# A change to a kernel

A Trainium2 kernel in raw Bass. Each change is traced through the code before it is run; then its result is given, and at the end why.

## The inputs

From the reference program:

~~~python
kernel_name = 'mk_conv_attn_hybrid_d2_conv_nchw128_4fc5e9'
~~~

The reference program's inputs, by name, type and shape:

~~~text
x: float32 [4, 128, 64, 64]
L0_conv_w1: float32 [64, 128]
L0_conv_b1: float32 [64]
L0_conv_a1: float32 []
L0_conv_w2: float32 [64, 128]
L0_conv_b2: float32 [64]
L0_conv_a2: float32 []
L0_conv_wa: float32 [128, 128]
L0_conv_ba: float32 [128]
L0_conv_aa: float32 []
L1_ffn_W: float32 [128, 128]
L1_ffn_V: float32 [128, 128]
L1_ffn_gamma: float32 [128]
L1_ffn_beta: float32 [128]
~~~

## The kernel

This version passes the check below. Parts that the changes do not touch are left out, as marked.

~~~python
import concourse.bass as bass
from concourse import mybir
from contextlib import ExitStack
from math import log
F32 = mybir.dt.float32
F16 = mybir.dt.float16
I32 = mybir.dt.int32
ACT = mybir.ActivationFunctionType
ALU = mybir.AluOpType
AX = mybir.AxisListType
def hybrid_kernel(nc, x, w1, b1, a1, w2, b2, a2, wa, ba, aa, W, V, gamma, beta, out):
    B, C, T = x.shape
    CH = w1.shape[0]
    BLK = 512
    NB = T // BLK
# ... lines 16 to 22 left out
    LEN = 16
    CHUNKS = T // LEN
    WARM = 12
    COLS = B * CHUNKS
# ... lines 27 to 30 left out
    with ExitStack() as ctx:
        def sb(name, shape, dt=F32):
            return ctx.enter_context(nc.sbuf_tensor(name, shape, dt))
        def signal(name):
            return ctx.enter_context(nc.semaphore(name))
        X = sb("X", [C, B * T])
        REG = sb("REG", [C, 32768])
        def f32(at, n):
            return REG[:, at:at + n]
        def f16(at, n):
            return REG[:, at:at + n // 2].bitcast(F16)
        SET = 12288
# ... lines 43 to 48 left out
        u_hi = [f16(0, T), f16(16384, T)]
        u_lo = [f16(2048, T), f16(18432, T)]
        t_hi = [f16(8192, T), f16(20480, T)]
        t_lo = [f16(10240, T), f16(22528, T)]
        WORK = 2 * SET
        p_hi = [f16(WORK + 512 * j, 1024) for j in range(4)]
        p_lo = [f16(WORK + 2048 + 512 * j, 1024) for j in range(2)]
        p_full = [f32(WORK + 3072 + 1024 * j, 1024) for j in range(2)]
        sum_run, sum_end = f32(WORK + 5120, 1024), f32(WORK + 6144, BLK)
        o_copy, o_norm = f32(WORK + 7168, BLK), f32(WORK + 7680, BLK)
        pos = [[f32(WORK + 1536 * h + 512 * j, BLK) for j in range(3)] for h in range(2)]
        neg = [f32(WORK + 3072 + 512 * j, BLK) for j in range(3)]
        hi_tmp = f16(WORK + 4608, BLK)
        WX_SLOT = [1, 3, 0, 2]
        wx = f32(0, B * T)
        ys = f32(B * T, B * T).rearrange("p (s c) -> p s c", c=COLS)
        w_t = sb("w_t", [C, 5, C])
        w_in = f32(WORK + 5120, 5 * C).rearrange("p (j c) -> p j c", c=C)
        w1_t, w2_t, wa_t, W_t, V_t = [w_t[:, j, :] for j in range(5)]
        ident = sb("ident", [C, C])
        ident16 = sb("ident16", [C, C], F16)
        group_mean = sb("group_mean", [C, C])
        scratch = sb("scratch", [C, 4, BLK])
        ones = sb("ones", [C, C])
        zero = sb("zero", [C, 1])
        ba_row = sb("ba_row", [1, C])
        a_row = sb("a_row", [1, 4])
        bias12 = sb("bias12", [C, 2])
        neg_a = sb("neg_a", [C, 4])
        lift = sb("lift", [C, 2])
        gb = sb("gb", [C, 2])
        gn_st = sb("gn_st", [C, NB, 6])
        gn_mv = sb("gn_mv", [C, 2])
        gn_ms = sb("gn_ms", [C, 2])
        gn_w = sb("gn_w", [C, 5])
# ... lines 84 to 92 stand in the diff
        tile_max = scratch[:, 3, 16:20]
        m_hi = scratch[0:4, 3, 64:128].bitcast(F16)
        m_lo = scratch[0:4, 3, 128:192].bitcast(F16)
# ... lines 96 to 104 stand in the diff
        PS = ctx.enter_context(nc.psum_tensor("PS", [C, 8 * BLK], F32))
        def bank(j, n=1):
            return PS[:, j * BLK:(j + n) * BLK]
# ... lines 108 to 147 left out
        sums_ready = signal("sums_ready")
        inv_ready = signal("inv_ready")
        inv_turned = signal("inv_turned")
        inv_hi_made = signal("inv_hi_made")
        inv_split = signal("inv_split")
        inv_spread = signal("inv_spread")
# ... lines 154 to 161 stand in the diff
        lane_back = [signal(f"lane_back{l}") for l in lanes]
        lane_copied = [signal(f"lane_copied{l}") for l in lanes]
        lane_done = [signal(f"lane_done{l}") for l in lanes]
        lane_stored = [signal(f"lane_stored{l}") for l in lanes]
# ... lines 166 to 170 left out
        z_ready = [signal(f"z_ready{g}") for g in range(NG)]
        y_ready = [signal(f"y_ready{g}") for g in range(NG)]
        start_set = signal("start_set")
# ... lines 174 to 180 stand in the diff
        out_v = out.rearrange("b c t -> c b t")
        def cols(b, q):
            return bass.ds(b * T + q * BLK, BLK)
        def blk(q):
            return bass.ds(q * BLK, BLK)
        wx_steps = wx.rearrange("p (n s) -> p n s", s=LEN)
# ... lines 187 to 200 stand in the diff
            block, unit = (ib + 1, p + 8) if p < 8 else (ib + 2, p - 8)
            if isinstance(block, int) and block >= NB:
# ... lines 203 to 206 left out
        def wx_cols(b, q):
            return bass.ds(WX_SLOT[b] * T + q * BLK, BLK)
        def after(m):
            return 6 if m < B else 7
        def before(m, ib):
            return (m, ib - 1) if not isinstance(ib, int) or ib else (m - 1, NB - 1)
        SEQ = CHUNKS - 1
        def state(s):
# ... lines 215 to 220 stand in the diff
        def _(sp):
            for b in range(B):
                sp.dma_start(X[:, b * T:(b + 1) * T], x[b]).then_inc(x_loaded[b], 16)
                if b == 0:
                    for half in range(2):
                        rows = slice(CH * half, CH * half + CH)
                        sp.dma_start(w_in[rows, 0, :], w1).then_inc(w_loaded, 16)
                        sp.dma_start(w_in[rows, 1, :], w2).then_inc(w_loaded, 16)
                        sp.dma_start(bias12[rows, 0:1], b1).then_inc(w_loaded, 16)
                        sp.dma_start(bias12[rows, 1:2], b2).then_inc(w_loaded, 16)
                    for j, w in enumerate((wa, W, V)):
                        sp.dma_start(w_in[:, 2 + j, :], w).then_inc(w_loaded, 16)
                    sp.dma_start(gb[:, 0:1], gamma).then_inc(w_loaded, 16)
                    sp.dma_start(gb[:, 1:2], beta).then_inc(w_loaded, 16)
                    sp.dma_start(ba_row[:, :], ba).then_inc(w_loaded, 16)
                    for j, a in enumerate((a1, a2, aa)):
                        sp.dma_start(a_row[0:1, j:j + 1], a).then_inc(w_loaded, 16)
            for b in range(B):
                with sp.Fori(0, NB) as ib:
                    for row, part in ((CH, m_hi), (CH + 1, m_lo)):
                        if row == CH:
                            sp.wait_ge(m_ready, b * NB + ib + 1)
# ... lines 243 to 249 stand in the diff
        @block.tensor
        def _(pe):
            pe.sem_inc(proj_done, 1)
            pe.sem_inc(pv_done, 3)
# ... lines 254 to 345 left out
            def column_sums(m, ib, others=()):
                nb = m * NB + ib
                pe.wait_ge(sums_folded, nb + 1)
                pe.wait_ge(o_normed, nb + 1)
                for sem, events in others:
                    pe.wait_ge(sem, events)
                if m < B:
                    for t in range(4):
                        last = nc.tensor.matmul(small_bank[:, t:t + 1], sum_end[:, t * 128:(t + 1) * 128],
                                                ones[:, 0:1], start=True, stop=True)
                else:
                    last = nc.tensor.matmul(small_bank, ones[:, :], sum_end, start=True, stop=True)
                last.then_inc(sums_ready, 1)
# ... lines 359 to 369 left out
            def lane_turn(l, x_q, j, staged):
                if staged:
                    pe.wait_ge(lane_staged[l], j + 1)
                pe.wait_ge(lane_stored[l], j)
                for t in range(4):
                    last = nc.tensor.transpose(bank(lane_bank[l])[:, t * 128:(t + 1) * 128],
                                               x_q[:, t * 128:(t + 1) * 128], ident[:, :])
                last.then_inc(lane_turned[l], 1)
            def lane_return(l, j):
                pe.wait_ge(lane_normed[l], j + 1)
                for t in range(4):
                    last = nc.tensor.transpose(bank(lane_bank[l])[:, t * 128:(t + 1) * 128],
                                               lane_t[l][:, t * 128:(t + 1) * 128], ident[:, :])
                last.then_inc(lane_back[l], 1)
            def lane_product(l, kind, b, q, j):
                if kind == "tokens":
                    pe.wait_ge(t_lo_ready, j + 1)
                    turned = bank(lane_bank[l]).bitcast(F16)
                    for part, src in enumerate((t_hi, t_lo)):
                        for t in range(4):
                            last = nc.tensor.transpose(turned[:, part * BLK + t * 128:part * BLK + (t + 1) * 128],
                                                       src[b % 2][:, bass.ds(q * BLK + t * 128, 128)],
                                                       ident16[:, :])
                else:
                    pe.wait_ge(lane_copied[l], ffn_job(l, j) + 1)
                    last = nc.tensor.matmul(bank(lane_bank[l]), W_t, lane_x[l], start=True, stop=True)
                last.then_inc(lane_done[l], 1)
            def attend(m, follows):
                def body(ib):
                    has_before = follows or not isinstance(ib, int) or ib > 0
                    resumes = m + 1 < B and isinstance(ib, int) and ib == PAUSE
                    pm, pb = before(m, ib)
                    nb = m * NB + ib
                    chained = m < B - 1 or m == B - 1 and not (isinstance(ib, int) and ib == NB - 1)
# ... lines 404 to 412 stand in the diff
                        if unit:
                            max_scores(*unit)
                        if p >= 2:
                            weigh(m, ib, p - 2)
                        elif has_before and not resumes:
                            weigh(pm, pb, NP + p - 2)
                        if has_before:
                            if p == after(m):
                                column_sums(pm, pb, others)
                            if p == after(m) + 2 and pm < B:
                                turn_inverse(pm, pb)
                            if p == after(m) + 4 and pm < B:
                                spread_inverse(pm, pb)
                        norms_next = m + 1 < B and isinstance(ib, int) and ib == 0
# ... lines 427 to 444 stand in the diff
                if m < B:
                    with pe.Fori(1, PAUSE) as ib:
                        body(ib)
                    if m + 1 < B:
                        weigh(m, PAUSE - 1, NP - 2)
                        weigh(m, PAUSE - 1, NP - 1)
                        prepare(m + 1)
# ... lines 452 to 458 stand in the diff
                weigh(m, NB - 1, NP - 1)
                column_sums(m, NB - 1)
            gn_group(0)
            prepare(0)
            for v in range(LEAD):
                max_scores(0, v // 16, v % 16)
                if v == 17:
                    turn_max(0)
            for m in range(2 * B):
                if m >= B:
                    pe.wait_ge(lane_stored[0], (m - B + 1) * NB)
# ... lines 470 to 482 stand in the diff
                    gs = slice(g * GC, (g + 1) * GC)
                    prev = state(s - 1)[:, gs]
# ... lines 485 to 493 left out
            DONE = WARM + LEN
            with pe.If(far > 0):
                with pe.Fori(0, SEQ) as k:
                    for s in range(LEN):
                        prev = seq_cols(ys, (s - 1) % LEN, k + (1 if s else 0))
                        pe.wait_ge(y_ready[0], DONE + k * LEN + s)
# ... lines 500 to 502 left out
        def _(act):
            act.sem_inc(relu_done, 1)
            act.sem_inc(full_ready, 1)
# ... lines 506 to 511 left out
            def prepare(b):
# ... lines 513 to 524 left out
                def pair(i):
                    for h in range(2):
# ... lines 527 to 534 left out
                        if not isinstance(q, int) or q:
# ... lines 536 to 539 left out
                                                        bias=bias_s[:, 2 + j:3 + j] if j < 2 else 0.0)
                        last.then_inc(relu_done, 1)
                pair(0)
# ... lines 543 to 550 stand in the diff
                act.wait_ge(lane_normed[l], j + 1)
                nc.scalar.activation(t_hi[b % 2][:, blk(q)], lane_t[l], ACT.Copy).then_inc(t_hi_ready, 1)
            def lane_copy(l, j):
                act.wait_ge(lane_back[l], ffn_job(l, j) + 1)
                nc.scalar.activation(lane_x[l], bank(lane_bank[l]), ACT.Copy).then_inc(lane_copied[l], 1)
            def lane_store(l, kind, b, q, j):
                act.wait_ge(lane_done[l], j + 1)
                if kind == "tokens":
                    turned = bank(lane_bank[l]).bitcast(F16)
                    nc.scalar.activation(u_hi[b % 2][:, blk(q)], turned[:, 0:BLK], ACT.Copy)
                    last = nc.scalar.activation(u_lo[b % 2][:, blk(q)], turned[:, BLK:2 * BLK], ACT.Copy)
                else:
                    last = nc.scalar.activation(wx[:, wx_cols(b, q)], bank(lane_bank[l]), ACT.Copy)
                last.then_inc(lane_stored[l], 1)
            def copy_out(m, ib):
                nb = m * NB + ib
                act.wait_ge(pv_done, (nb + 1) * 16 + 3)
                act.wait_ge(o_normed, nb + 1)
                nc.scalar.activation(o_copy, o_bank, ACT.Copy).then_inc(o_copied, 1)
            def attend(m, follows):
                scale = 1.0 if m < B else C ** -0.5
                bias = lift[:, 0:1] if m < B else lift[:, 1:2]
                def body(ib):
                    has_before = follows or not isinstance(ib, int) or ib > 0
                    for p in range(NP):
                        n = m * 128 + ib * 16 + p
                        src = bank(p % 2 * 2, 2)
                        act.wait_ge(scores_ready, n + 1)
                        act.wait_ge(pv_done, n)
                        nc.scalar.activation(p_hi[p % 4], src, ACT.Exp, bias=bias, scale=scale) \
                            .then_inc(hi_ready, 1)
                        act.wait_ge(lo_ready, n)
                        act.wait_ge(sum_added, n)
                        nc.scalar.activation(p_full[p % 2], src, ACT.Exp, bias=bias, scale=scale) \
# ... lines 585 to 600 stand in the diff
                        body(ib)
                    if m + 1 < B:
                        prepare(m + 1)
# ... lines 604 to 620 stand in the diff
                for g in range(NG):
                    gs = slice(g * GC, (g + 1) * GC)
                    dst = state(s)[:, gs]
# ... lines 624 to 627 left out
            DONE = WARM + LEN
            with act.If(far > 0):
                with act.Fori(0, SEQ) as k:
                    for s in range(LEN):
                        act.wait_ge(z_ready[0], DONE + k * LEN + s + 1)
                        nc.scalar.activation(seq_cols(ys, s, k + 1), z_buf[:, 0:B].rearrange("p (b o) -> p b o", o=1),
                                             ACT.Sigmoid, bias=shift).then_inc(y_ready[0], 1)
        @block.vector
        def _(dve):
            dve.sem_inc(lo_ready, 1)
            dve.sem_inc(o_normed, 1)
            dve.sem_inc(query_split, 2)
            dve.sem_inc(act_done, 1)
            dve.sem_inc(key_split, 1)
            steps = [0]
            def link(ins):
                ins.then_inc(dve_step, 1)
                steps[0] += 1
                dve.wait_ge(dve_step, steps[0])
            def rsqrt(src, v, y, w, after_each, guess=True, rounds=3):
                if guess:
                    after_each(nc.vector.tensor_scalar(v, src, 1e-5, None, ALU.add))
                    after_each(nc.vector.tensor_scalar(w.bitcast(I32), v.bitcast(I32), 1, None,
                                                       ALU.logical_shift_right))
                    after_each(nc.vector.tensor_scalar(y.bitcast(I32), w.bitcast(I32), -1.0, GUESS,
                                                       ALU.mult, ALU.add))
                for _ in range(rounds):
                    after_each(nc.vector.tensor_tensor(w, y, y, ALU.mult))
                    after_each(nc.vector.scalar_tensor_tensor(out=w, in0=w, scalar=-0.5, in1=v, op0=ALU.mult,
                                                              op1=ALU.mult))
                    after_each(nc.vector.scalar_tensor_tensor(out=y, in0=w, scalar=1.5, in1=y, op0=ALU.add,
                                                              op1=ALU.mult))
            def gn_count(b, q):
                nc.vector.bn_stats(gn_st[:, q, :], X[:, b * T + q * BLK:b * T + (q + 1) * BLK]).then_inc(gn_counted, 1)
            def gn_channels(b):
                dve.wait_ge(gn_counted, (b + 1) * NB)
                link(nc.vector.bn_aggr(gn_mv[:, :], gn_st[:, :, :].rearrange("p q s -> p (q s)")))
                mean, var = gn_mv[:, 0:1], gn_mv[:, 1:2]
                nc.vector.tensor_copy(gn_ms[:, 0:1], mean)
                link(nc.vector.tensor_tensor(gn_w[:, 2:3], mean, mean, ALU.mult))
                nc.vector.tensor_tensor(gn_ms[:, 1:2], var, gn_w[:, 2:3], ALU.add).then_inc(gn_sums, 1)
            def gn_scale(b):
                dve.wait_ge(gn_mean, b + 1)
                link(nc.vector.tensor_copy(gn_ms[:, :], small_bank[:, 0:2]))
                link(nc.vector.tensor_tensor(gn_w[:, 2:3], gn_ms[:, 0:1], gn_ms[:, 0:1], ALU.mult))
                link(nc.vector.tensor_tensor(gn_w[:, 0:1], gn_ms[:, 1:2], gn_w[:, 2:3], ALU.subtract))
                rsqrt(gn_w[:, 0:1], gn_w[:, 0:1], gn_w[:, 1:2], gn_w[:, 2:3], link)
# ... lines 675 to 678 left out
            def gn_bias(b):
                dve.wait_ge(gn_shift, b + 1)
                link(nc.vector.tensor_tensor(bias_s[:, 0:2], bias12[:, :], small_bank[:, 0:2], ALU.add))
                nc.vector.tensor_scalar(bias_s[:, 2:4], bias_s[:, 0:2], -1.0, None, ALU.mult)
                nc.vector.tensor_tensor(ba_s, ba_row[0:1, :], small_bank[0:1, 128:256], ALU.add) \
                    .then_inc(gn_done, 1)
            def prepare(b):
# ... lines 686 to 691 left out
                def split_query(q, h):
                    dve.wait_ge(query_copied, b * NB + q + 1)
                    nc.vector.tensor_tensor(query_b[s][0:CH, blk(q)], pos[h][0][0:CH, :], query_a[s][0:CH, blk(q)],
                                            ALU.subtract).then_inc(query_split, 1)
                def pair(i):
# ... lines 697 to 709 stand in the diff
                        nc.vector.tensor_copy(key_a[s][0:CH, blk(q)], key[0:CH, :])
                        nc.vector.tensor_copy(hi_tmp[CH:C, :], key[CH:C, :]).then_inc(key_copied, 1)
# ... lines 712 to 715 left out
                with dve.Fori(1, NB // 2) as i:
                    pair(i)
                split_query(NB - 1, 1)
            def reduce_max(b, ib, p):
# ... lines 720 to 723 left out
                nc.vector.reduce_max(part_max[:, p:p + 1], mx_bank, AX.X).then_inc(mx_read, 1)
            def find_max(g):
                dve.wait_ge(mx_read, (g + 1) * 16)
                dve.wait_ge(max_turned, g)
                nc.vector.tensor_reduce(tile_max, part_max.rearrange("p (t k) -> p t k", k=4),
                                        AX.X, ALU.max).then_inc(max_found, 1)
# ... lines 730 to 747 left out
            def split_inverse(m, ib):
                nb = m * NB + ib
                turned = small_bank[0:4, 0:128]
                dve.wait_ge(inv_turned, nb + 1)
                nc.vector.tensor_scalar(inv_hi, turned, INV, None, ALU.mult).then_inc(inv_hi_made, 1)
                dve.wait_ge(inv_hi_made, nb + 1)
                nc.vector.scalar_tensor_tensor(out=inv_lo, in0=turned, scalar=INV, in1=inv_hi,
                                               op0=ALU.mult, op1=ALU.subtract).then_inc(inv_split, 1)
            def normalise(m, ib):
                nb = m * NB + ib
                dve.wait_ge(inv_spread, nb + 1)
                dve.wait_ge(o_copied, nb + 1)
                dve.wait_ge(x_updated, nb)
                nc.vector.scalar_tensor_tensor(out=o_norm, in0=small_bank, scalar=1.0 / INV, in1=o_copy,
                                               op0=ALU.mult, op1=ALU.mult).then_inc(o_normed, 1)
            def invert_half(m, ib, half):
                nb = m * NB + ib
                hs = slice(half * HALF, (half + 1) * HALF)
                dve.wait_ge(sums_ready, nb + 1)
                dve.wait_ge(x_updated, nb)
                nc.vector.reciprocal(o_norm[:, hs], small_bank[:, hs]).then_inc(inv_made, 1)
            def weight(m, ib):
                nb = m * NB + ib
                dve.wait_ge(inv_made, 2 * (nb - B * NB) + 2)
                dve.wait_ge(o_copied, nb + 1)
                nc.vector.tensor_tensor(o_norm, o_norm, o_copy, ALU.mult).then_inc(o_normed, 1)
            def lane_stats(l, j, done):
                dve.wait_ge(lane_turned[l], j + 1)
                for t in range(4):
                    last = nc.vector.bn_stats(lane_st[:, 4 * l + t, :], bank(lane_bank[l])[:, t * 128:(t + 1) * 128])
                last.then_inc(lane_step[l], 1)
                dve.wait_ge(lane_step[l], done + 1)
                nc.vector.tensor_copy(lane_w[:, 2, 4 * l:4 * l + 4], lane_st[:, 4 * l:4 * l + 4, 1])
                for t in range(4):
                    last = nc.vector.bn_aggr(lane_mv[:, 4 * l + t, :], lane_st[:, 4 * l + t, :])
                last.then_inc(lane_step[l], 1)
                dve.wait_ge(lane_step[l], done + 2)
            def lane_rsqrt(l, j, part):
                done = [2 + 6 * part]
                def after_each(ins):
                    ins.then_inc(lane_step[l], 1)
                    done[0] += 1
                    dve.wait_ge(lane_step[l], j * STEPS + done[0])
# ... lines 791 to 794 left out
            def lane_norm(l, j):
                for t in range(4):
                    ts, k = slice(t * 128, (t + 1) * 128), 4 * l + t
                    last = nc.vector.tensor_scalar(lane_t[l][:, ts], bank(lane_bank[l])[:, ts], lane_mv[:, k, 0:1],
                                                   lane_w[:, 1, k:k + 1], ALU.subtract, ALU.mult)
                last.then_inc(lane_normed[l], 1)
            def lane_lo(l, b, q, j):
                dve.wait_ge(t_hi_ready, j + 1)
                nc.vector.tensor_tensor(t_lo[b % 2][:, blk(q)], lane_t[l], t_hi[b % 2][:, blk(q)], ALU.subtract) \
                    .then_inc(t_lo_ready, 1)
            def lane_count(l, b, q, j):
                dve.wait_ge(lane_stored[l], j + 1)
                nc.vector.bn_stats(bn_st[:, bass.ds(b * NB + q, 1), :], wx[:, wx_cols(b, q)]).then_inc(wx_counted, 1)
            def attend(m, follows):
                def body(ib):
                    has_before = follows or not isinstance(ib, int) or ib > 0
                    chained = m < B - 1 or m == B - 1 and not (isinstance(ib, int) and ib == NB - 1)
                    norms_next = m + 1 < B and isinstance(ib, int) and ib == 0
                    for p in range(NP):
# ... lines 814 to 823 left out
                        if has_before:
# ... lines 825 to 832 left out
                            else:
                                if p in (after(m), after(m) + 1):
# ... lines 835 to 842 stand in the diff
                                lane_rsqrt(l, j, 0)
                            if p == 4 + 6 * l:
                                lane_rsqrt(l, j, 1)
# ... lines 846 to 854 stand in the diff
                            if p == 2:
                                dve.wait_ge(x_loaded[m + 1], 16)
# ... lines 857 to 862 left out
                body(0)
                if m < B:
                    with dve.Fori(1, PAUSE) as ib:
                        body(ib)
                    if m + 1 < B:
                        prepare(m + 1)
# ... lines 869 to 875 stand in the diff
                invert_half(m, NB - 1, 1)
                weight(m, NB - 1)
# ... lines 878 to 882 left out
                if v == 17:
                    split_max(0)
# ... lines 885 to 899 stand in the diff
            link(nc.vector.tensor_tensor(bn_mv[:, 4:5], bn_mv[:, 3:4], gb[:, 0:1], ALU.mult))
            link(nc.vector.tensor_tensor(bn_mv[:, 6:7], bn_mv[:, 0:1], bn_mv[:, 4:5], ALU.mult))
# ... lines 902 to 904 left out
            def batch_cols(g, s):
                if s >= WARM:
                    return wx_steps[:, g * GC:(g + 1) * GC, s - WARM], 0
                return wx_steps[:, g * GC:(g + 1) * GC - 1, LEN - WARM + s], 1
            for s in range(WARM + LEN):
                for g in range(NG):
                    src, skip = batch_cols(g, s)
                    z = z_buf[:, g * GC + skip:(g + 1) * GC]
                    if s == 0:
                        if g == 0:
                            link(nc.vector.memset(z_buf, 0.0))
                        nc.vector.tensor_scalar(z, src, gain, None, ALU.mult).then_inc(z_ready[g], 1)
                    else:
                        dve.wait_ge(vy_ready[g], s)
                        nc.vector.scalar_tensor_tensor(out=z, in0=src, scalar=gain,
                                                       in1=bank(g)[:, skip:GC], op0=ALU.mult,
                                                       op1=ALU.add).then_inc(z_ready[g], 1)
# ... lines 922 to 926 left out
            for g in range(NG):
                dve.wait_ge(y_ready[g], WARM + LEN)
            dve.wait_ge(start_set, 1)
            began = y_began.rearrange("p (b k) -> p b k", b=B)[:, :, 1:CHUNKS]
            ended = ys[:, LEN - 1, :].rearrange("p (b k) -> p b k", b=B)[:, :, 0:CHUNKS - 1]
            diff = z_buf[:, 0:B * (CHUNKS - 1)].rearrange("p (b k) -> p b k", b=B)
            link(nc.vector.tensor_tensor(diff, began, ended, ALU.subtract))
            link(nc.vector.tensor_tensor(diff, diff, diff, ALU.mult))
            link(nc.vector.tensor_scalar(diff, diff, CLOSE * CLOSE, None, ALU.is_le))
            nc.vector.tensor_reduce(gap[:, 0:1], diff, AX.XY, ALU.min).then_inc(gap_ready, 1)
            dve.wait_ge(gap_max, 1)
            link(nc.vector.tensor_reduce(gap[0:1, 1:2], small_bank[0:1, 0:128], AX.X, ALU.min))
            nc.vector.tensor_scalar(flag[0:1, 0:1], gap[0:1, 1:2], -1.0, 1.0, ALU.mult, ALU.add) \
# ... lines 940 to 942 left out
            DONE = WARM + LEN
            with dve.If(far > 0):
                with dve.Fori(0, SEQ) as k:
                    for s in range(LEN):
                        dve.wait_ge(vy_ready[0], DONE - 1 + k * LEN + s + 1)
                        src = wx_steps[:, :, s].rearrange("p (b k) -> p b k", b=B)[:, :, bass.ds(k + 1, 1)]
                        nc.vector.scalar_tensor_tensor(
                            out=z_buf[:, 0:B].rearrange("p (b o) -> p b o", o=1), in0=src, scalar=gain,
# ... lines 951 to 960 stand in the diff
            pool.sem_inc(sum_added, 1)
            pool.sem_inc(value_split, 2)
            made = [0]
            def link(ins):
                ins.then_inc(pool_step, 1)
                made[0] += 1
                pool.wait_ge(pool_step, made[0])
# ... lines 968 to 972 left out
            link(nc.gpsimd.memset(group_mean[:, :], 1.0 / GROUP))
            for s in range(2):
                link(nc.gpsimd.memset(key_b[s][CH:CH + 2, :], MROW))
# ... lines 976 to 978 left out
            link(nc.gpsimd.affine_select(out=gm, in_=gm, compare_op=ALU.is_ge, fill=0.0, base=0,
                                         pattern=[[-GROUP, C // GROUP], [0, GROUP]], channel_multiplier=1))
            link(nc.gpsimd.affine_select(out=gm, in_=gm, compare_op=ALU.is_ge, fill=0.0, base=GROUP - 1,
# ... lines 982 to 985 left out
            def prepare(b):
                s = b % 2
                with pool.Fori(0, NB // 2) as i:
                    for h in range(2):
# ... lines 990 to 992 left out
                        nc.gpsimd.tensor_tensor(value_hi[s][:, q], pos[h][2], zeros(C, BLK), ALU.add) \
# ... lines 994 to 998 left out
            def update(m, ib):
                nb = m * NB + ib
                pool.wait_ge(o_normed, nb + 2)
                x_b = X[:, cols(m % B, ib)]
                nc.gpsimd.tensor_tensor(x_b, x_b, o_norm, ALU.add).then_inc(x_updated, 1)
            def attend(m, follows):
                def body(ib):
                    has_before = follows or not isinstance(ib, int) or ib > 0
                    for p in range(NP):
                        nb = m * NB + ib
                        n = nb * 16 + p
                        full = p_full[p % 2]
                        pool.wait_ge(full_ready, n + 2)
                        pool.wait_ge(sum_added, n + 1)
                        if p == 0:
                            pool.wait_ge(sums_folded, nb)
                        if p == 0:
                            last = nc.gpsimd.tensor_tensor(sum_run, full, zeros(C, 1024), ALU.add)
                        else:
                            last = nc.gpsimd.tensor_tensor(sum_run, sum_run, full, ALU.add)
                        last.then_inc(sum_added, 1)
                        if p == NP - 1:
                            pool.wait_ge(sum_added, n + 2)
                            pool.wait_ge(sums_ready, nb)
                            nc.gpsimd.tensor_tensor(sum_end, sum_run[:, 0:BLK], sum_run[:, BLK:2 * BLK], ALU.add) \
                                .then_inc(sums_folded, 1)
                        if p == after(m) + 5 and has_before:
                            update(*before(m, ib))
                body(0)
                if m < B:
                    with pool.Fori(1, PAUSE) as ib:
                        body(ib)
                    if m + 1 < B:
                        prepare(m + 1)
                    body(PAUSE)
                    body(PAUSE + 1)
                else:
                    with pool.Fori(1, NB) as ib:
                        body(ib)
            prepare(0)
# ... lines 1039 to 1044 stand in the diff
    import numpy as _np
    import concourse.bacc as _bacc
    from concourse import mybir as _mybir
# ... lines 1048 to 1052 left out
    for name in _INS:
# ... lines 1054 to 1056 left out
        elif a.ndim < 2:
            a = a.reshape(-1, 1)
        arrays[f"in_{name}"] = a
        args.append(nc.dram_tensor(f"in_{name}", a.shape, _mybir.dt.from_np(a.dtype), kind="ExternalInput").ap())
    args.append(nc.dram_tensor("out_0", (n, c, h * w), _mybir.dt.float32, kind="ExternalOutput").ap())
# ... lines 1062 to 1064 left out
~~~

## The check

Each version is built for the chip and then run in the instruction-level simulator with its race detector on. The run must end, and the outputs must be finite and agree with the reference within bounds. A version can fail by a data race, a semaphore race, a deadlock, NaN or inf, wrong values, a read of memory that it has not written, or a refusal by the build. The simulator fills memory that was never written with NaN and refuses most reads of bytes that still belong to an earlier tile. The race detector takes semaphore waits and drains, with what follows from them, as order. Queue order serves between TensorE's matmuls and transposes, except in the row-tile case below; on another engine it does not order a compute instruction's write after an earlier compute instruction's read, whatever the distance. It also counts as data races, when nothing orders them, two engines on one PSUM bank and 32-partition quadrant, reads included; two matmuls from different row tiles of one tiling mode into one bank and quadrant; and two Pool instructions in which different Q7 cores both read or both write the same 16 partitions, the cores being counted from each operand's start partition. A wait on an engine's compute instruction covers its earlier compute instructions. Most reads of SBUF or PSUM bytes last written under another tensor's name are refused, padding included.

## Change 1, to the kernel above

~~~diff
--- before.py
+++ after.py
@@ -84,9 +84,9 @@
         w_s = scratch[:, 1, 0:3 * C].rearrange("p (j c) -> p j c", c=C)
         bias_s = sb("bias_s", [C, 4])
         ba_s = scratch[0:1, 1, 3 * C:4 * C]
-        lane_st = sb("lane_st", [C, 16, 6])
-        lane_mv = sb("lane_mv", [C, 16, 2])
-        lane_w = sb("lane_w", [C, 3, 16])
+        lane_st = sb("lane_st", [C, 8, 6])
+        lane_mv = sb("lane_mv", [C, 8, 2])
+        lane_w = sb("lane_w", [C, 3, 8])
         bn_st = sb("bn_st", [C, B * NB, 6])
         bn_mv = sb("bn_mv", [C, 10])
         part_max = scratch[:, 3, 0:16]
@@ -96,9 +96,9 @@
         inv_sum = scratch[:, 3, 20:24]
         inv_hi = scratch[0:4, 3, 192:256].bitcast(F16)
         inv_lo = scratch[0:4, 3, 256:320].bitcast(F16)
-        lane_bank = (7, 6, 0, 1)
-        lane_x = [scratch[:, 0, :], scratch[:, 1, :], f32(WORK, BLK), f32(WORK + 512, BLK)]
-        lane_t = [scratch[:, 2, :], scratch[:, 3, :], f32(WORK + 1024, BLK), f32(WORK + 1536, BLK)]
+        lane_bank = (7, 6)
+        lane_x = [scratch[:, 0, :], scratch[:, 1, :]]
+        lane_t = [scratch[:, 2, :], scratch[:, 3, :]]
         y_began, z_buf = [scratch[:, 2 * j:2 * j + 2, :].rearrange("p a c -> p (a c)") for j in range(2)]
         gap = sb("gap", [C, 4])
         flag = sb("flag", [1, 1], I32)
@@ -154,8 +154,8 @@
         inv_made = signal("inv_made")
         o_normed = signal("o_normed")
         x_updated = signal("x_updated")
-        lanes = range(4)
-        lane_staged = [signal(f"lane_staged{l}") for l in range(2)]
+        lanes = range(2)
+        lane_staged = [signal(f"lane_staged{l}") for l in lanes]
         lane_turned = [signal(f"lane_turned{l}") for l in lanes]
         lane_step = [signal(f"lane_step{l}") for l in lanes]
         lane_normed = [signal(f"lane_normed{l}") for l in lanes]
@@ -174,7 +174,9 @@
         gap_ready = signal("gap_ready")
         gap_max = signal("gap_max")
         flag_ready = signal("flag_ready")
+        states_final = signal("states_final")
         out_ready = signal("out_ready")
+        last_ready = signal("last_ready")
         stored = signal("stored")
         block = ctx.enter_context(nc.Block())
         x_v = x.rearrange("b c t -> c b t")
@@ -187,14 +189,17 @@
         GUESS = float(0x5f3759df)
         RSQRT = 12
         STEPS = RSQRT + 2
-        def jobs(m):
+        LAG = 2
+        def jobs(m, ib):
             found = []
             if B - 1 <= m < 2 * B - 1:
-                found.append((0, "tokens", m - (B - 1), (m - (B - 1)) * NB))
+                found.append((0, "tokens", m - (B - 1), ib, (m - (B - 1)) * NB + ib))
+            elif m == 2 * B - 1 and not (isinstance(ib, int) and ib < LAG):
+                found.append((0, "ffn", B - 1, ib - LAG, B * NB + ib - LAG))
             if m > B:
-                found.append((1, "ffn", m - B - 1, (m - B - 1) * NB))
+                found.append((1, "ffn", m - B - 1, ib, (m - B - 1) * NB + ib))
             return found
-        LAST = [[(l, B - 1, (B * NB, (B - 1) * NB, 0, 0)[l] + r, 4 * r + l) for l in lanes] for r in range(NB // 4)]
+        LAST = [(0, B - 1, NB - 2, B * NB + NB - LAG), (1, B - 1, NB - 1, (B - 1) * NB)]
         LEAD = 24
         PAUSE = NB - 2
         def max_unit(m, ib, p):
@@ -215,6 +220,10 @@
             if s >= WARM:
                 return ys[:, s - WARM, :]
             return y_began if s == WARM - 1 else ys[:, LEN // 2 + s % 2, :]
+        def last_sum(b):
+            first = WX_SLOT[b] * CHUNKS
+            return (X[:, b * T:(b + 1) * T].rearrange("p (k s) -> p k s", s=LEN),
+                    ys[:, :, first:first + CHUNKS].rearrange("p s k -> p k s"))
         def seq_cols(buf, s, k):
             return buf[:, s, :].rearrange("p (b k) -> p b k", b=B)[:, :, bass.ds(k, 1)]
         @block.sync
@@ -243,7 +252,10 @@
                         sp.dma_start(query_b[b % 2][row:row + 1, blk(ib)].rearrange("o (t p) -> o t p", p=128),
                                      part).then_inc(m_moved, 16)
             for b in range(B):
-                sp.wait_ge(out_ready, b + 1)
+                if b < B - 1:
+                    sp.wait_ge(out_ready, b + 1)
+                else:
+                    sp.wait_ge(last_ready, 1)
                 sp.dma_start(out[b], X[:, b * T:(b + 1) * T]).then_inc(stored, 16)
             sp.wait_ge(stored, 16 * B)
         W_LOADS = 16 * (8 + 3 + 3 + 3)
@@ -404,9 +416,9 @@
                     others = []
                     if m < B - 1 and not (isinstance(ib, int) and ib == 0):
                         others.append((gn_scaled, m + 2))
-                    for l, kind, b, j0 in jobs(m):
-                        if kind == "tokens":
-                            others.append((lane_normed[l], j0 + ib + 1))
+                    for l, kind, b, q, j in jobs(m, ib):
+                        if l == 0:
+                            others.append((lane_normed[l], j + 1))
                     for p in range(NP):
                         scores(m, ib, p)
                         unit = max_unit(m, ib, p)
@@ -427,18 +439,19 @@
                         if p == 12 and chained:
                             pe.wait_ge(o_normed, nb + 1)
                             turn_max(nb + 1)
-                        for l, kind, b, j0 in jobs(m):
-                            j = j0 + ib
+                        for l, kind, b, q, j in jobs(m, ib):
                             if p == 2 + 6 * l:
                                 lane_turn(l, lane_x[l], j, True)
                             if p == 13 and kind == "ffn":
+                                if l == 0:
+                                    pe.wait_ge(o_normed, nb + 1)
                                 lane_return(l, j)
                             if p == 15:
                                 if kind == "tokens":
                                     pe.wait_ge(o_normed, nb + 1)
                                     if chained:
                                         pe.wait_ge(m_ready, nb + 2)
-                                lane_product(l, kind, b, ib, j)
+                                lane_product(l, kind, b, q, j)
                         if p == NP - 1 and norms_next:
                             gn_group(m + 1)
                 body(0)
@@ -452,7 +465,10 @@
                     body(PAUSE)
                     body(PAUSE + 1)
                 else:
-                    with pe.Fori(1, NB) as ib:
+                    first = LAG if m == 2 * B - 1 else 1
+                    for ib in range(1, first):
+                        body(ib)
+                    with pe.Fori(first, NB) as ib:
                         body(ib)
             def finish(m):
                 weigh(m, NB - 1, NP - 2)
@@ -470,13 +486,12 @@
                 attend(m, follows=m > 0)
             finish(2 * B - 1)
             pe.wait_ge(x_updated, 2 * B * NB)
-            for batch_jobs in LAST:
-                for l, b, j, q in batch_jobs:
-                    lane_turn(l, X[:, b * T + q * BLK:b * T + (q + 1) * BLK], j, False)
-                for l, b, j, q in batch_jobs:
-                    lane_return(l, j)
-                for l, b, j, q in batch_jobs:
-                    lane_product(l, "ffn", b, q, j)
+            for l, b, q, j in LAST:
+                lane_turn(l, X[:, b * T + q * BLK:b * T + (q + 1) * BLK], j, False)
+            for l, b, q, j in LAST:
+                lane_return(l, j)
+            for l, b, q, j in LAST:
+                lane_product(l, "ffn", b, q, j)
             pe.wait_ge(bn_ready, 1)
             for s in range(1, WARM + LEN):
                 for g in range(NG):
@@ -543,8 +558,8 @@
                 with act.Fori(1, NB // 2) as i:
                     pair(i)
                 copy_query(NB - 1, 1)
-            def lane_stage(l, b, q, j):
-                act.wait_ge(x_updated, ((B if l else 0) + b) * NB + q + 1)
+            def lane_stage(l, kind, b, q, j):
+                act.wait_ge(x_updated, ((B if kind == "ffn" else 0) + b) * NB + q + 1)
                 act.wait_ge(lane_done[l], j)
                 nc.scalar.activation(lane_x[l], X[:, cols(b, q)], ACT.Copy).then_inc(lane_staged[l], 1)
             def lane_hi(l, b, q, j):
@@ -585,16 +600,15 @@
                             .then_inc(full_ready, 1)
                         if p == 1 and has_before:
                             copy_out(*before(m, ib))
-                        for l, kind, b, j0 in jobs(m):
-                            j = j0 + ib
+                        for l, kind, b, q, j in jobs(m, ib):
                             if p == 5 * l:
-                                lane_stage(l, b, ib, j)
+                                lane_stage(l, kind, b, q, j)
                             if p == 7 and kind == "tokens":
-                                lane_hi(l, b, ib, j)
+                                lane_hi(l, b, q, j)
                             if p == 13 and kind == "ffn":
                                 lane_copy(l, j)
                             if p == 15:
-                                lane_store(l, kind, b, ib, j)
+                                lane_store(l, kind, b, q, j)
                 body(0)
                 if m < B:
                     with act.Fori(1, PAUSE) as ib:
@@ -604,17 +618,19 @@
                     body(PAUSE)
                     body(PAUSE + 1)
                 else:
-                    with act.Fori(1, NB) as ib:
+                    first = LAG if m == 2 * B - 1 else 1
+                    for ib in range(1, first):
+                        body(ib)
+                    with act.Fori(first, NB) as ib:
                         body(ib)
             prepare(0)
             for m in range(2 * B):
                 attend(m, follows=m > 0)
             copy_out(2 * B - 1, NB - 1)
-            for batch_jobs in LAST:
-                for l, b, j, q in batch_jobs:
-                    lane_copy(l, j)
-                for l, b, j, q in batch_jobs:
-                    lane_store(l, "ffn", b, q, j)
+            for l, b, q, j in LAST:
+                lane_copy(l, j)
+            for l, b, q, j in LAST:
+                lane_store(l, "ffn", b, q, j)
             act.wait_ge(bn_ready, 1)
             shift = bn_mv[:, 5:6]
             for s in range(WARM + LEN):
@@ -697,13 +713,13 @@
                     for h in range(2):
                         q = 2 * i + h
                         n = b * NB + q
+                        if not isinstance(q, int) or q:
+                            split_query(q - 1, 1 - h)
                         dve.wait_ge(relu_done, n + 2)
                         for j in range(3):
                             last = nc.vector.scalar_tensor_tensor(out=pos[h][j], in0=neg[j], scalar=neg_a[:, j:j + 1],
                                                                   in1=pos[h][j], op0=ALU.mult, op1=ALU.add)
                         last.then_inc(act_done, 1)
-                        if not isinstance(q, int) or q:
-                            split_query(q - 1, 1 - h)
                         dve.wait_ge(act_done, n + 2)
                         dve.wait_ge(key_split, n + 1)
                         key = pos[h][1]
@@ -835,8 +851,7 @@
                                     invert_half(pm, pb, p - after(m))
                                 if p == after(m) + 2:
                                     weight(pm, pb)
-                        for l, kind, b, j0 in jobs(m):
-                            j = j0 + ib
+                        for l, kind, b, q, j in jobs(m, ib):
                             if p == 2 + 6 * l:
                                 lane_stats(l, j, j * STEPS)
                             if p == 3 + 6 * l:
@@ -846,9 +861,9 @@
                             if p == 5 + 6 * l:
                                 lane_norm(l, j)
                             if p == 9 and kind == "tokens":
-                                lane_lo(l, b, ib, j)
+                                lane_lo(l, b, q, j)
                             if p == 15 and kind == "ffn":
-                                lane_count(l, b, ib, j)
+                                lane_count(l, b, q, j)
                         if p == 13 and chained:
                             split_max(m * NB + ib + 1)
                         if norms_next:
@@ -869,7 +884,10 @@
                     body(PAUSE)
                     body(PAUSE + 1)
                 else:
-                    with dve.Fori(1, NB) as ib:
+                    first = LAG if m == 2 * B - 1 else 1
+                    for ib in range(1, first):
+                        body(ib)
+                    with dve.Fori(first, NB) as ib:
                         body(ib)
             def finish(m):
                 invert_half(m, NB - 1, 0)
@@ -885,15 +903,14 @@
             for m in range(2 * B):
                 attend(m, follows=m > 0)
             finish(2 * B - 1)
-            for r, batch_jobs in enumerate(LAST):
-                for l, b, j, q in batch_jobs:
-                    lane_stats(l, j, (j - r) * STEPS + 2 * r)
-                link(nc.vector.tensor_copy(lane_w[:, 0, :], lane_mv[:, :, 1]))
-                rsqrt(lane_w[:, 0, :], lane_w[:, 0, :], lane_w[:, 1, :], lane_w[:, 2, :], link)
-                for l, b, j, q in batch_jobs:
-                    lane_norm(l, j)
-                for l, b, j, q in batch_jobs:
-                    lane_count(l, b, q, j)
+            for l, b, q, j in LAST:
+                lane_stats(l, j, j * STEPS)
+            link(nc.vector.tensor_copy(lane_w[:, 0, :], lane_mv[:, :, 1]))
+            rsqrt(lane_w[:, 0, :], lane_w[:, 0, :], lane_w[:, 1, :], lane_w[:, 2, :], link)
+            for l, b, q, j in LAST:
+                lane_norm(l, j)
+            for l, b, q, j in LAST:
+                lane_count(l, b, q, j)
             dve.wait_ge(wx_counted, B * NB)
             link(nc.vector.bn_aggr(bn_mv[:, 0:2], bn_st[:, :, :].rearrange("p j s -> p (j s)")))
             rsqrt(bn_mv[:, 1:2], bn_mv[:, 7:8], bn_mv[:, 3:4], bn_mv[:, 8:9], link)
@@ -951,10 +968,9 @@
                             in1=bank(0)[:, 0:B].rearrange("p (b o) -> p b o", o=1),
                             op0=ALU.mult, op1=ALU.add).then_inc(z_ready[0], 1)
                 dve.wait_ge(y_ready[0], DONE + SEQ * LEN)
-            for b in range(B):
-                x_b = X[:, b * T:(b + 1) * T].rearrange("p (k s) -> p k s", s=LEN)
-                first = WX_SLOT[b] * CHUNKS
-                y_b = ys[:, :, first:first + CHUNKS].rearrange("p s k -> p k s")
+            dve.sem_inc(states_final, 1)
+            for b in range(B - 1):
+                x_b, y_b = last_sum(b)
                 nc.vector.tensor_tensor(x_b, x_b, y_b, ALU.add).then_inc(out_ready, 1)
         @block.gpsimd
         def _(pool):
@@ -1039,6 +1055,9 @@
             for m in range(2 * B):
                 attend(m, follows=m > 0)
             update(2 * B - 1, NB - 1)
+            pool.wait_ge(states_final, 1)
+            x_b, y_b = last_sum(B - 1)
+            nc.gpsimd.tensor_tensor(x_b, x_b, y_b, ALU.add).then_inc(last_ready, 1)
 _INS = ['x', 'L0_conv_w1', 'L0_conv_b1', 'L0_conv_a1', 'L0_conv_w2', 'L0_conv_b2', 'L0_conv_a2', 'L0_conv_wa',
         'L0_conv_ba', 'L0_conv_aa', 'L1_ffn_W', 'L1_ffn_V', 'L1_ffn_gamma', 'L1_ffn_beta']
 def kernel(**inputs):
~~~

### Trace

**Step 1. The diff, hunk by hunk.** Here B=4, T=4096, NB=8 and LAG=2, since `u_lo` starts at T//2=2048 and `WX_SLOT` has four entries.
- `lane_st`, `lane_mv`, `lane_w`: 16 columns become 8.
- `lane_bank`, `lane_x`, `lane_t`: lanes 2 and 3 go (banks 0 and 1, REG at WORK).
- `lanes = range(2)`; `lane_staged` follows.
- New semaphores `states_final` and `last_ready`.
- `jobs(m, ib)` yields (l, kind, b, q, j); m=7 gains lane 0 "ffn" work, b=3, q=ib-2. `LAST` shrinks to two jobs.
- `last_sum` is added; SP waits `last_ready` for batch 3.
- PE: `others`, an `o_normed` wait before lane 0's `lane_return`, the product's q, loops split at LAG, a shorter tail.
- ACT: `lane_stage` takes its kind; loops and tail likewise.
- DVE: `split_query` moves ahead of the `relu_done` wait; loops and tail; the last sums cover b<3.
- Pool: the batch 3 sum.

**Step 2. Shapes and counts.** Lane slices `4*l:4*l+4` reach 8, which matches. Lane 0 jobs: tokens j=0..31, then m=7 ib=2..7 gives j=32..37 with q=0..5, then LAST gives q=6, j=32+8-2=38. Lane 1: j=0..23, then q=7, j=24. `wx_counted` sees 24+6+2=32=B*NB. Every row of `bn_st` is filled.

**Step 3. Lane steps.** Each job in the loop adds 14 to `lane_step`. LAST starts lane 0 at 38*14=532 and lane 1 at 24*14=336, exactly what has accumulated. The shared `rsqrt` uses `dve_step` through `link`, counted in Python. `ffn_job` is left out; the earlier LAST already used lane 0 with j=32 and 33.

**Step 4. Is X ready when staged?** At m=7, ib=2, ACT waits `x_updated` >= (4+3)*8+0+1=57, the update of block 56. Pool does that at p=12 of body ib=1, from ACT, PE and DVE work of that same body. A middle trip, ib=5, waits 60, updated in body 4; ib=7 waits 62. No cycle forms.

**Step 5. Loop split.** PE, ACT and DVE all run body(0), body(1), then Fori(2,8) for m=7; integer ib 0 and 1 give no lane 0 job. Pool has no job calls, so Fori(1,8) leaves its block order unchanged. For the other m>=B, `first` is 1.

**Step 6. Where does batch 3 of wx land?** Slot 2 is REG 8192..12287, which held `t_hi[0]` and `t_lo[0]`. These belong to the m=6 tokens; m=7 uses set 1 from 16384. The first store waits `lane_done` at ib=2, p=15, well after PE's m=6 reads in its queue. `lane_x[0]` is overwritten by `lane_copy` only after `lane_back`, which covers PE's transposes.

**Step 7. Does the moved `split_query` hang?** It needs `query_copied` for q-1. ACT's guard `if not isinstance(q, int) or q:` stands before `last.then_inc(relu_done, 1)`, and the closing `copy_query(NB - 1, 1)` suggests that it guards the copy of q-1; its body is left out. On that order the copy already came before the `relu_done` that DVE used to wait for first, so it cannot need DVE's work of trip q. The operands are `pos[1-h][0]`, covered by the previous trip's `act_done` wait, and `query_a`, covered by `query_copied`.

**Step 8. The Pool sum.** `dve.sem_inc(states_final, 1)` is by itself no completion signal for DVE's own instructions, but Pool needs only ACT's `ys`, whose `y_ready` DVE has waited for on both paths. Pool's own writes of X reach it through PE's `x_updated` >= 64, the lane chain and DVE. The SBUF operands are fp32 and start at partition 0. `out_ready` reaches 3, `last_ready` 1, `stored` 64.

**Step 9. Bank 7 in m=7.** The address of `small_bank` is left out. Lane 0 uses bank 7, and `column_sums` is made to wait for `lane_normed[0]`, while lane 0's writes wait for `o_normed`; these waits have a purpose only if `small_bank` lies in bank 7. Within a body: the p=2 turn waits `lane_stored[0]` >= j; the p=7 sums wait `lane_normed` >= j+1; the p=13 return waits `o_normed` >= nb+1, which follows DVE's reciprocals. Body ib=3 starts with `lane_stored` >= 33, so job 32's store is covered before that body's sums.

**Step 10. What covers the last job, j=37?** In body ib=7 at p=15, PE runs `lane_product(0, ...)` into bank 7, and ACT then reads that bank in `lane_store`, giving `lane_stored[0]`=38. No later body follows. PE goes to `finish(7)`: two `weigh` calls, then `column_sums(m, NB - 1)` with `others=()`, a matmul over all of `small_bank`. Its waits are `sums_folded` >= 64 and `o_normed` >= 64.
- `sums_folded` 64 comes from Pool after `full_ready` of p=15. ACT issues that exponential before the `if p == 15: lane_store(...)`, so the wait does not cover the store.
- `o_normed` 64 means block 62 normalised, at DVE p=9 of body 7.
- `weigh` is left out; the parts of p=15 it consumes are `p_hi`, before the store on ACT, and `p_lo`. DVE's step 15 ends with `lane_count`, which does wait `lane_stored`, but the printed order puts that in the job loop, after the omitted lines opening the step, where the low part belongs.

So neither printed wait orders ACT's read of bank 7 before PE's write.

**Step 11. Was this closed elsewhere?** `pe.wait_ge(lane_stored[0], (m - B + 1) * NB)` runs before attend(m) for m=4..7. For m=7 it asks 32, the last token job. On PE nothing asks 38 until LAST's `lane_turn`, which comes after `finish`. Previously lane 0 was idle in m=7, so `finish` needed no such wait. On PSUM the Trainium skill's page says that two engines in one bank and quadrant at once collide, and that the hardware does not arbitrate.

**Step 12. LAST after that.** `x_updated` >= 64 follows the final reciprocals, so the lane 0 turn into bank 7 is ordered against DVE; lane 1's turn waits `lane_stored[1]` >= 24. Both close.

**Step 13. Weighing.** Counts, shapes, the moved split and the Pool sum hold on the printed lines. The one open place is the final `column_sums` against job 37's `lane_store` in bank 7, for want of a `lane_stored[0]` wait. The forecast is a data race on that PSUM bank; the remaining doubt is the omitted `weigh` and the omitted bank of `small_bank`.

Verdict before the run: it fails with a data race (chance of passing: 13 in 100).

### Result

The version failed with a data race.

~~~text
PsumBankConflict: PSUM bank conflict (core 0): PE WRITE(PS) and the earlier Activation READ(PS) both use PSUM bank 7, partitions 0-31, and nothing orders them: the earlier instruction is Activation instruction #2554 and engine PE is only synchronized with Activation instructions through #2553.
Prior Instruction I-12612 : ACT Activation out=[dt.float32@REG_set:R[Activation_tmp_12610][[32768, 128], [1, 512]]] in=[dt.float32@PS_set+3584:[[4096, 128], [1, 512]], 0, 1, 0] func=ActivationFunctionType.Copy  update:S[lane_stored0]++1
Current Instruction I-8578 :  PE Matmult wait:S[o_normed]>=64 out=[dt.float32@PS_set+3584:[[4096, 128], [1, 512]]] in=[dt.float32@REG_set+30720:[[32768, 128], [1, 512]], dt.float32@ones_set:[[128, 128], [1, 128]]] start_tensor_calc=True stop_tensor_calc=True tile_size=(128, 128) tile_position=(0, 0)  update:S[sums_ready]++1
~~~

## Trying a fix

Step 10 found this fault. Activation instruction #2554, which updates `lane_stored0`, is job 37's `lane_store`; PE I-8578, waiting `o_normed`>=64, is the final `column_sums` write to bank 7. A repair can supply a PE wait for 38 stores; only the call in `finish` lacks such cover.

~~~diff
--- before.py
+++ after.py
@@ -474,5 +474,5 @@
                 weigh(m, NB - 1, NP - 2)
                 weigh(m, NB - 1, NP - 1)
-                column_sums(m, NB - 1)
+                column_sums(m, NB - 1, [(lane_stored[0], B * NB + NB - LAG)])
             gn_group(0)
             prepare(0)
~~~

Lane 0 stores jobs 0 to 37 before `finish`, so the wait for 32 + 8 - 2 = 38 covers the read of bank 7. ACT needs only the already issued `lane_product` for that store, so no cycle forms, and job 38 is turned after the wait. No space is added. The risk is a second fault in the new tail or the Pool sum, parts of which rest on left-out lines; the counts printed favour a pass. Chance of passing: 84 in 100.

The patched version passed the check.

The pass confirms that one wait for the 38th store orders job 37's read before the last `column_sums`, and that the check finds no second fault behind it; the patched version was not run on a chip. The patch cures the fault. It gives up only the overlap of that store with this write, which the shared bank forbids anyway, and keeps all of the change.

## Why change 1 failed

The rule comes from the message and the Trainium skill's PSUM page: PE and ACT on one bank and quadrant must be ordered. The chip does not arbitrate, so an overlap there would raise an error and mostly give ACT's read wrong data. Before the change lane 0 had no job in `m` = 7, and the `lane_stored[0]` >= 32 wait ahead of `attend(7)` covered its last token store.

The trace in hindsight. Steps 10 and 11 decided it, and both hold: the message names exactly the pair that they left open.

Step 9 inferred from the printed waits that `small_bank` lies in bank 7, as the line that places it is left out; PS+3584 confirms it. Step 10's doubt that `weigh` might carry an order is settled by "only synchronized with Activation instructions through #2553". Step 7 leaned on ACT's partly omitted `pair`. The patched version keeps the moved `split_query`, the Pool sum and the smaller lane arrays, so the simulator's check has no objection to them together.

To carry over. When pipelined work on a shared PSUM bank and quadrant is moved into the last trips of a loop, check the code after the loop: the last job's reader must be ordered before another engine's next write to that bank and quadrant, by a wait there or by a chain of waits or drains, since the next trip's wait that covered earlier jobs never comes.
